# Scratch output of the second-norm Square pass, and carrier instructions for waits around the bn statistics and the FP6 quantise and dequantise steps

A Trainium2 kernel in raw Bass, reviewed for correctness before it was run.

## The reference

~~~python
import numpy as np
import jax
import jax.numpy as jnp
def _softmax(x, axis=-1):
    return jax.nn.softmax(x, axis=axis)
def _gelu(x):
    return jax.nn.gelu(x, approximate=True)
def _silu(x):
    return jax.nn.silu(x)
def _sigmoid(x):
    return jax.nn.sigmoid(x)
def _layernorm(x, axis=-1, eps=1e-05):
    m = jnp.mean(x, axis=axis, keepdims=True)
    v = jnp.var(x, axis=axis, keepdims=True)
    return (x - m) / jnp.sqrt(v + eps)
def _scatter_add(tgt, idx, src, axis=0):
    return tgt.at[idx].add(src)
def _segment_sum(src, seg, n):
    return jax.ops.segment_sum(src, seg, n)
kernel_name = 'mk_prb_d1_jaxref_r4_3993e7'
def setup_inputs(seed: int=0):
    np.random.seed(seed)
    _w = jnp.asarray
    def _L0_attn_setup():
        import jax, jax.numpy as jnp
        from jax import lax
        import numpy as np
        D_MODEL = 256
        EXPAND = 2
        D_INNER = D_MODEL * EXPAND
        D_STATE = 16
        D_CONV = 4
        DECAY = 0.95
        LN_EPS = 1e-05
        def _ssm_block(x, W_in, conv_w, conv_b, W_x, B_log, W_out, ln_g, ln_b):
            b, s, _ = x.shape
            d_inner = W_in.shape[0] // 2
            d_conv = conv_w.shape[-1]
            xz = jnp.einsum('bsd,ed->bse', x, W_in)
            x_inner, z = jnp.split(xz, 2, axis=-1)
            xc = jnp.transpose(x_inner, (0, 2, 1))
            conv = lax.conv_general_dilated(xc, conv_w, window_strides=(1,), padding=[(d_conv - 1, 0)], feature_group_count=d_inner)
            conv = conv + conv_b[None, :, None]
            x_conv = jax.nn.silu(jnp.transpose(conv, (0, 2, 1)))
            sp = jnp.einsum('bsd,nd->bsn', x_conv, W_x)
            _s_B, s_C = jnp.split(sp, 2, axis=-1)
            B = jnp.exp(B_log)
            def step(h, xt):
                h = DECAY * h + xt
                return (h, h)
            h0 = jnp.zeros((b, d_inner), dtype=x.dtype)
            _, h = lax.scan(step, h0, jnp.swapaxes(x_conv, 0, 1))
            h = jnp.swapaxes(h, 0, 1)
            y = h * jnp.einsum('bsn,dn->bsd', s_C, B)
            y = y * jax.nn.silu(z)
            y = jnp.einsum('bsd,od->bso', y, W_out)
            resid = x + y
            mu = jnp.mean(resid, axis=-1, keepdims=True)
            var = jnp.var(resid, axis=-1, keepdims=True)
            return (resid - mu) * lax.rsqrt(var + LN_EPS) * ln_g + ln_b
        key = jax.random.key(seed)
        ks = jax.random.split(key, 9)
        b, s = (4, 512)
        scale = 1.0 / np.sqrt(D_MODEL)
        inner_scale = 1.0 / np.sqrt(D_INNER)
        return {'x': jax.random.normal(ks[0], (b, s, D_MODEL), dtype=jnp.float32), 'W_in': jax.random.normal(ks[1], (2 * D_INNER, D_MODEL), dtype=jnp.float32) * scale, 'conv_w': jax.random.normal(ks[2], (D_INNER, 1, D_CONV), dtype=jnp.float32) * 0.5, 'conv_b': jax.random.normal(ks[3], (D_INNER,), dtype=jnp.float32) * 0.1, 'W_x': jax.random.normal(ks[4], (2 * D_STATE, D_INNER), dtype=jnp.float32) * inner_scale, 'B_log': jax.random.normal(ks[5], (D_INNER, D_STATE), dtype=jnp.float32) * 0.05, 'W_out': jax.random.normal(ks[6], (D_MODEL, D_INNER), dtype=jnp.float32) * inner_scale, 'ln_g': jnp.ones((D_MODEL,), dtype=jnp.float32), 'ln_b': jnp.zeros((D_MODEL,), dtype=jnp.float32)}
    _L0_attn_in = _L0_attn_setup()
    def _L0_ffn_setup():
        import jax, jax.numpy as jnp
        import numpy as np
        BLOCK_SIZE = 32
        FP6_E2M3_MAX = 7.5
        def _build_fp6_e2m3_grid():
            vals = set()
            for bits in range(64):
                s = bits >> 5 & 1
                e = bits >> 3 & 3
                m = bits & 7
                v = m / 8.0 if e == 0 else (1.0 + m / 8.0) * 2.0 ** (e - 1)
                vals.add(-v if s else v)
            return np.array(sorted(vals), dtype=np.float32)
        _GRID = jnp.asarray(_build_fp6_e2m3_grid())
        def _nearest_on_grid(x, grid):
            idx = jnp.clip(jnp.searchsorted(grid, x), 0, grid.shape[0] - 1)
            idx_lo = jnp.maximum(idx - 1, 0)
            v_hi = grid[idx]
            v_lo = grid[idx_lo]
            return jnp.where(jnp.abs(x - v_lo) <= jnp.abs(x - v_hi), v_lo, v_hi)
        def _mx_quantize(t, eps=1e-30):
            rows, K = t.shape
            blocks = t.reshape(rows, K // BLOCK_SIZE, BLOCK_SIZE)
            scales = jnp.maximum(jnp.max(jnp.abs(blocks), axis=-1) / FP6_E2M3_MAX, eps)
            q = _nearest_on_grid(blocks / scales[..., None], _GRID)
            return (q, scales)
        key = jax.random.key(seed)
        k1, k2, k3 = jax.random.split(key, 3)
        x = jax.random.normal(k1, (8, 2048, 256), dtype=jnp.float32)
        weight = jax.random.normal(k2, (256, 256), dtype=jnp.float32) * 0.02
        bias = jax.random.normal(k3, (256,), dtype=jnp.float32) * 0.02
        return {'x': x, 'weight': weight, 'bias': bias}
    _L0_ffn_in = _L0_ffn_setup()
    _d = {'L0_attn_x': _L0_attn_in['x'], 'L0_attn_W_in': _L0_attn_in['W_in'], 'L0_attn_conv_w': _L0_attn_in['conv_w'], 'L0_attn_conv_b': _L0_attn_in['conv_b'], 'L0_attn_W_x': _L0_attn_in['W_x'], 'L0_attn_B_log': _L0_attn_in['B_log'], 'L0_attn_W_out': _L0_attn_in['W_out'], 'L0_attn_ln_g': _L0_attn_in['ln_g'], 'L0_attn_ln_b': _L0_attn_in['ln_b'], 'L0_ffn_weight': _L0_ffn_in['weight'], 'L0_ffn_bias': _L0_ffn_in['bias']}
    _x0 = _d['L0_attn_x']
    _d['L0_attn_x'] = jax.random.normal(jax.random.fold_in(jax.random.key(seed), 1), (4, 1024, 256), dtype=_x0.dtype)
    del _x0
    return _d
def reference(L0_attn_x, L0_attn_W_in, L0_attn_conv_w, L0_attn_conv_b, L0_attn_W_x, L0_attn_B_log, L0_attn_W_out, L0_attn_ln_g, L0_attn_ln_b, L0_ffn_weight, L0_ffn_bias):
    def _L0_attn_ref(x, W_in, conv_w, conv_b, W_x, B_log, W_out, ln_g, ln_b):
        import jax, jax.numpy as jnp
        from jax import lax
        import numpy as np
        D_MODEL = 256
        EXPAND = 2
        D_INNER = D_MODEL * EXPAND
        D_STATE = 16
        D_CONV = 4
        DECAY = 0.95
        LN_EPS = 1e-05
        def _ssm_block(x, W_in, conv_w, conv_b, W_x, B_log, W_out, ln_g, ln_b):
            b, s, _ = x.shape
            d_inner = W_in.shape[0] // 2
            d_conv = conv_w.shape[-1]
            xz = jnp.einsum('bsd,ed->bse', x, W_in)
            x_inner, z = jnp.split(xz, 2, axis=-1)
            xc = jnp.transpose(x_inner, (0, 2, 1))
            conv = lax.conv_general_dilated(xc, conv_w, window_strides=(1,), padding=[(d_conv - 1, 0)], feature_group_count=d_inner)
            conv = conv + conv_b[None, :, None]
            x_conv = jax.nn.silu(jnp.transpose(conv, (0, 2, 1)))
            sp = jnp.einsum('bsd,nd->bsn', x_conv, W_x)
            _s_B, s_C = jnp.split(sp, 2, axis=-1)
            B = jnp.exp(B_log)
            def step(h, xt):
                h = DECAY * h + xt
                return (h, h)
            h0 = jnp.zeros((b, d_inner), dtype=x.dtype)
            _, h = lax.scan(step, h0, jnp.swapaxes(x_conv, 0, 1))
            h = jnp.swapaxes(h, 0, 1)
            y = h * jnp.einsum('bsn,dn->bsd', s_C, B)
            y = y * jax.nn.silu(z)
            y = jnp.einsum('bsd,od->bso', y, W_out)
            resid = x + y
            mu = jnp.mean(resid, axis=-1, keepdims=True)
            var = jnp.var(resid, axis=-1, keepdims=True)
            return (resid - mu) * lax.rsqrt(var + LN_EPS) * ln_g + ln_b
        return _ssm_block(x, W_in, conv_w, conv_b, W_x, B_log, W_out, ln_g, ln_b)
    def _L0_ffn_ref(x, weight, bias):
        import jax, jax.numpy as jnp
        import numpy as np
        BLOCK_SIZE = 32
        FP6_E2M3_MAX = 7.5
        def _build_fp6_e2m3_grid():
            vals = set()
            for bits in range(64):
                s = bits >> 5 & 1
                e = bits >> 3 & 3
                m = bits & 7
                v = m / 8.0 if e == 0 else (1.0 + m / 8.0) * 2.0 ** (e - 1)
                vals.add(-v if s else v)
            return np.array(sorted(vals), dtype=np.float32)
        _GRID = jnp.asarray(_build_fp6_e2m3_grid())
        def _nearest_on_grid(x, grid):
            idx = jnp.clip(jnp.searchsorted(grid, x), 0, grid.shape[0] - 1)
            idx_lo = jnp.maximum(idx - 1, 0)
            v_hi = grid[idx]
            v_lo = grid[idx_lo]
            return jnp.where(jnp.abs(x - v_lo) <= jnp.abs(x - v_hi), v_lo, v_hi)
        def _mx_quantize(t, eps=1e-30):
            rows, K = t.shape
            blocks = t.reshape(rows, K // BLOCK_SIZE, BLOCK_SIZE)
            scales = jnp.maximum(jnp.max(jnp.abs(blocks), axis=-1) / FP6_E2M3_MAX, eps)
            q = _nearest_on_grid(blocks / scales[..., None], _GRID)
            return (q, scales)
        batch_shape = x.shape[:-1]
        in_features = x.shape[-1]
        x2 = x.astype(jnp.float32).reshape(-1, in_features)
        w2 = weight.astype(jnp.float32)
        xq, xs = _mx_quantize(x2)
        wq, ws = _mx_quantize(w2)
        xd = (xq * xs[..., None]).reshape(x2.shape)
        wd = (wq * ws[..., None]).reshape(w2.shape)
        out = xd @ wd.T + bias
        return out.reshape(*batch_shape, -1)
    x = L0_attn_x
    xn = _layernorm(x, axis=-1)
    x = x + _L0_attn_ref(xn, L0_attn_W_in, L0_attn_conv_w, L0_attn_conv_b, L0_attn_W_x, L0_attn_B_log, L0_attn_W_out, L0_attn_ln_g, L0_attn_ln_b) + _L0_ffn_ref(xn, L0_ffn_weight, L0_ffn_bias)
    return x
_drawn_inputs = setup_inputs
def setup_inputs(seed=0):
    import zlib
    import numpy as np
    out = dict(_drawn_inputs(seed))
    spreads = {'L0_attn_ln_g': (1.0, 0.2), 'L0_attn_ln_b': (0.0, 0.1)}
    factors = {'L0_ffn_bias': 4.665}
    for name, (base, spread) in spreads.items():
        noise = np.random.default_rng([zlib.crc32(name.encode()), seed]).standard_normal(out[name].shape)
        drawn = base * np.exp(spread * noise) if base else spread * noise
        out[name] = jnp.asarray(drawn.astype(out[name].dtype))
    for name, factor in factors.items():
        out[name] = (out[name] * factor).astype(out[name].dtype)
    return out
~~~

## The kernel before

This version failed with a data race:

~~~text
RaceCondition: Single-core race (core 0)
WRITE(sq_out) without proper synchronization with prior op WRITE(sq_out) which is Activation instruction #76, but this WRITE is only synchronized with Activation instructions through #75.
Prior Instruction I-446 : ACT Activation wait:S[nmu2_ready]>=1 out=[dt.bfloat16@sq_out_set:[[256, 128], [1, 256]], dt.float32@ssq_set:[[8, 128], [1, 1]]] in=[dt.float32@rs_set:[[2048, 128], [1, 256]], dt.float32@nmu2_set:[[8, 128], [1, 1]], 1, 0] func=ActivationFunctionType.Square  update:S[sq_done]++1
Current Instruction I-447 : ACT Activation out=[dt.bfloat16@sq_out_set:[[256, 128], [1, 256]], dt.float32@ssq_set+1:[[8, 128], [1, 1]]] in=[dt.float32@rs_set+256:[[2048, 128], [1, 256]], dt.float32@nmu2_set+1:[[8, 128], [1, 1]], 1, 0] func=ActivationFunctionType.Square  update:S[sq_done]++1
~~~

~~~python
from contextlib import ExitStack
import numpy as np
import concourse.bass as bass
from concourse import mybir
F32 = mybir.dt.float32
F32R = mybir.dt.float32r
FP8 = mybir.dt.float8e4
U32 = mybir.dt.uint32
BF16 = mybir.dt.bfloat16
ALU = mybir.AluOpType
ACT = mybir.ActivationFunctionType
AX = mybir.AxisListType
P = 128
DECAY = 0.95
LN_EPS = 1e-5
FP6_MAX = 7.5
SCALE_EPS = 1e-30
BLOCK = 32
FP8_SHIFT = 64.0
YLO_POOL = (0, 2)
def wait(eng, sem, count):
    if isinstance(count, int) and count <= 0:
        return
    eng.wait_ge(sem, count)
def build(nc, x, w_in, conv_w, conv_b, w_x, b_log, w_out, ln_g, ln_b, ffn_w, ffn_b, out):
    NB, SEQ, DM = x.shape
    DI = w_in.shape[1] // 2
    NS = w_x.shape[2] // 2
    KM = DM // P
    NCH = DI // P
    NT = SEQ // P
    HT = NT // 2
    HALF = SEQ // 2
    TAPS = conv_w.shape[2]
    NBLK = DM // BLOCK
    LAST = NB - 1
    XS = 3
    with ExitStack() as ctx:
        def sb(name, shape, dt=F32):
            return ctx.enter_context(nc.sbuf_tensor(name, shape, dt))
        def ps(name, shape, dt=F32):
            return ctx.enter_context(nc.psum_tensor(name, shape, dt))
        def sem(name):
            return ctx.enter_context(nc.semaphore(name))
        ident = sb("ident", [P, P])
        ones_r = sb("ones_r", [P, P], F32R)
        w_in_hi = sb("w_in_hi", [P, KM, 2 * DI], F32R)
        w_in_lo = sb("w_in_lo", [P, KM, 2 * DI], F32R)
        w_out_hi = sb("w_out_hi", [P, NCH, DM], F32R)
        w_out_lo = sb("w_out_lo", [P, NCH, DM], F32R)
        w_ffn_hi = sb("w_ffn_hi", [P, KM, DM], F32R)
        w_ffn_lo = sb("w_ffn_lo", [P, KM, DM], F32R)
        w_x_t = sb("w_x_t", [P, NCH, 2 * NS])
        b_t = sb("b_t", [P, DI], F32R)
        b_mask = sb("b_mask", [P, 2])
        cw = sb("cw", [P, NCH, TAPS])
        cb = sb("cb", [P, NCH])
        g_row = sb("g_row", [P, DM])
        bias_hi = sb("bias_hi", [P, DM], F32R)
        bias_rows = sb("bias_rows", [P, DM], F32R)
        decay = sb("decay", [P, 1])
        minus_half = sb("minus_half", [P, NT])
        x_in = sb("x_in", [P, XS, NT, DM])
        mv = sb("mv", [P, NT, 2])
        bn6 = sb("bn6", [P, NT, 6])
        ve1 = sb("ve1", [P, NT])
        nm1 = sb("nm1", [P, NT])
        rstd1 = sb("rstd1", [P, XS, NT])
        nmr1 = sb("nmr1", [P, NT])
        rstd1_now = sb("rstd1_now", [P, NT])
        xn = sb("xn", [P, NT, DM])
        amax = sb("amax", [P, NT * NBLK])
        s64 = sb("s64", [P, NT * NBLK])
        sinv = sb("sinv", [P, NT * NBLK])
        xq8 = sb("xq8", [P, NT, DM], FP8)
        xn_hi = sb("xn_hi", [P, KM, SEQ], F32R)
        xn_lo = sb("xn_lo", [P, KM, SEQ], F32R)
        xd_hi = sb("xd_hi", [P, KM, SEQ], F32R)
        xd_lo = sb("xd_lo", [P, KM, SEQ], F32R)
        tap0 = sb("tap0", [P, 2, SEQ])
        xc = sb("xc", [P, NCH, SEQ])
        sz = sb("sz", [P, 2, SEQ])
        hy = sb("hy", [P, NCH, SEQ])
        y_hi = sb("y_hi", [P, NCH, SEQ], F32R)
        y_lo = sb("y_lo", [P, NCH, SEQ], F32R)
        s_hi = sb("s_hi", [P, SEQ], F32R)
        s_lo = sb("s_lo", [P, SEQ], F32R)
        rs = sb("rs", [P, NT, DM])
        fx = sb("fx", [P, NT, DM])
        rsum = sb("rsum", [P, NT])
        nmu2 = sb("nmu2", [P, NT])
        ssq = sb("ssq", [P, NT])
        ve2 = sb("ve2", [P, NT])
        rstd2 = sb("rstd2", [P, NT])
        nmr2 = sb("nmr2", [P, NT])
        sq_out = sb("sq_out", [P, DM], BF16)
        w_in_f = rs[:, :, :].rearrange("p (k a) n -> p k (a n)", k=KM)
        w_out_f = fx[:, 0:4, :]
        w_ffn_nat = fx[:, 4:6, :]
        w_tmp = fx[:, 6:8, :]
        w_tmp2 = hy[:, 2, 0:KM * DM].rearrange("p (a n) -> p a n", a=KM)
        bias_a = hy[:, 3, 0:DM]
        bias_b = hy[:, 3, DM:2 * DM]
        nwb = KM * NBLK
        w_amax, w_s64, w_inv = (hy[:, 3, 2 * DM + i * nwb:2 * DM + (i + 1) * nwb] for i in range(3))
        wq8 = hy[:, 3, 3 * DM:3 * DM + KM * DM // 4].bitcast(FP8).rearrange("p (a n) -> p a n", a=KM)
        b_exp = xc[:, 2, 0:DI]
        b_exp_lo = xc[:, 2, DI:2 * DI]
        w_x_f = xc[:, 3, 0:NCH * 2 * NS].rearrange("p (c n) -> p c n", c=NCH)
        slot = [ps(f"slot{i}", [P, SEQ]) for i in range(3)]
        obank = [ps(f"obank{i}", [P, 2 * DM]) for i in range(2)]
        in0_loaded = [sem(f"in0_loaded{i}") for i in range(2)]
        x_loaded = sem("x_loaded")
        w_in_loaded = [sem(f"w_in_loaded{k}") for k in range(KM)]
        w_out_loaded = sem("w_out_loaded")
        w_ffn_loaded = sem("w_ffn_loaded")
        w_x_loaded = sem("w_x_loaded")
        b_loaded = sem("b_loaded")
        conv_loaded = [sem(f"conv_loaded{i}") for i in range(2)]
        row_loaded = [sem(f"row_loaded{i}") for i in range(3)]
        stored = [sem(f"stored{i}") for i in range(2)]
        ident_ready = sem("ident_ready")
        const_ready = sem("const_ready")
        w_in_hi_ready = sem("w_in_hi_ready")
        w_in_lo_ready = sem("w_in_lo_ready")
        w_out_hi_ready = sem("w_out_hi_ready")
        w_out_lo_ready = sem("w_out_lo_ready")
        w_x_ready = sem("w_x_ready")
        b_exp_ready = sem("b_exp_ready")
        b_ready = sem("b_ready")
        wstep = sem("wstep")
        wd_ready = sem("wd_ready")
        wd_t_ready = sem("wd_t_ready")
        w_ffn_hi_ready = sem("w_ffn_hi_ready")
        w_ffn_lo_ready = sem("w_ffn_lo_ready")
        bias_ready = sem("bias_ready")
        bn_done = sem("bn_done")
        mv_done = sem("mv_done")
        nm1_ready = sem("nm1_ready")
        ve1_ready = sem("ve1_ready")
        rstd1_ready = sem("rstd1_ready")
        nmr1_ready = sem("nmr1_ready")
        rstd1_kept = sem("rstd1_kept")
        xn_ready = sem("xn_ready")
        amax_done = sem("amax_done")
        s64_ready = sem("s64_ready")
        sinv_ready = sem("sinv_ready")
        xq_ready = sem("xq_ready")
        xd_ready = sem("xd_ready")
        tn_ready = sem("tn_ready")
        td_ready = sem("td_ready")
        xn_hi_ready = sem("xn_hi_ready")
        xn_lo_ready = sem("xn_lo_ready")
        xd_hi_ready = sem("xd_hi_ready")
        xd_lo_ready = sem("xd_lo_ready")
        x_ready = sem("x_ready")
        z_ready = sem("z_ready")
        taps_ready = sem("taps_ready")
        tap2_done = sem("tap2_done")
        tap1_done = sem("tap1_done")
        conv_ready = sem("conv_ready")
        sz_ready = sem("sz_ready")
        xc_ready = sem("xc_ready")
        scan_done = sem("scan_done")
        hsz_ready = sem("hsz_ready")
        s_ready = sem("s_ready")
        s_hi_ready = sem("s_hi_ready")
        s_lo_ready = sem("s_lo_ready")
        cb_ready = sem("cb_ready")
        y_ready = sem("y_ready")
        y_hi_ready = sem("y_hi_ready")
        ylo_pool = sem("ylo_pool")
        ylo_dve = sem("ylo_dve")
        o_ready = sem("o_ready")
        r_done = sem("r_done")
        f_done = sem("f_done")
        nmu2_ready = sem("nmu2_ready")
        sq_done = sem("sq_done")
        ve2_ready = sem("ve2_ready")
        rstd2_ready = sem("rstd2_ready")
        nmr2_ready = sem("nmr2_ready")
        norm_ready = sem("norm_ready")
        scaled_ready = sem("scaled_ready")
        out_ready = sem("out_ready")
        NPOOL = len(YLO_POOL)
        YLO_DVE = [c for c in range(NCH) if c not in YLO_POOL]
        NDVE = len(YLO_DVE)
        SLOT_X = [1, 0, 0, 1]
        SLOT_Z = [2, 1, 2, 0]
        SLOT_TN = [2, 1]
        SLOT_TD = [0, 2]
        SLOT_S = 0
        SLOT_CB = [2, 1, 0, 2]
        def half(g):
            return slice(g * HALF, (g + 1) * HALF)
        def two_banks(i):
            return slot[i][:, :].rearrange("p (k t) -> p k t", k=KM)
        def blocks(ap):
            return ap.rearrange("p t (k e) -> p (t k) e", e=BLOCK)
        def per_block(ap):
            return ap.unsqueeze(2).broadcast_to([P, ap.shape[1], BLOCK])
        def every_batch(first, step):
            step(0)
            with first.Fori(1, LAST) as b:
                step(b)
            step(LAST)
        block = ctx.enter_context(nc.Block())
        @block.sync
        def _(sp):
            def x_tiles(b, t0, n):
                return x[b, t0 * P:(t0 + n) * P, :].rearrange("(t p) d -> p t d", p=P)
            for g in range(2):
                sp.dma_start(x_in[:, 0, g * HT:(g + 1) * HT, :], x_tiles(0, g * HT, HT)).then_inc(in0_loaded[g], 16)
            sp.dma_start(w_out_f, w_out.rearrange("(c p) o -> p c o", p=P)).then_inc(w_out_loaded, 16)
            for b in range(1, XS):
                sp.dma_start(x_in[:, b, :, :], x_tiles(b, 0, NT)).then_inc(x_loaded, 16)
                sp.wait_ge(x_loaded, 16 * b)
            def store(b):
                for g in range(2):
                    sp.wait_ge(out_ready, 2 * b + g + 1)
                    sp.dma_start(out[b, half(g), :].rearrange("(t p) d -> p t d", p=P),
                                 fx[:, g * HT:(g + 1) * HT, :]).then_inc(stored[g], 16)
            sp.wait_ge(f_done, NT)
            sp.dma_start(x_in[:, 0, :, :], x_tiles(XS, 0, NT)).then_inc(x_loaded, 16)
            with sp.Fori(0, NB) as b:
                store(b)
            for g in range(2):
                sp.wait_ge(stored[g], 16 * NB)
        @block.gpsimd
        def _(pool):
            pool.memset(ident[:, :], 0.0).then_inc(ident_ready, 1)
            pool.wait_ge(ident_ready, 1)
            pool.affine_select(out=ident[:, :], in_=ident[:, :], compare_op=ALU.not_equal, fill=1.0,
                               base=0, pattern=[[-1, P]], channel_multiplier=1).then_inc(ident_ready, 1)
            pool.memset(minus_half[:, :], -0.5).then_inc(const_ready, 1)
            pool.memset(decay[:, :], DECAY).then_inc(const_ready, 1)
            pool.wait_ge(const_ready, 2)
            def rstd_1(b):
                wait(pool, ve1_ready, b + 1)
                pool.tensor_tensor(rstd1_now[:, :], ve1[:, :], minus_half[:, :], ALU.pow).then_inc(rstd1_ready, 1)
                wait(pool, rstd1_ready, b + 1)
                wait(pool, xn_ready, NT * b)
                wait(pool, nm1_ready, b + 1)
                pool.tensor_tensor(nmr1[:, :], nm1[:, :], rstd1_now[:, :], ALU.mult).then_inc(nmr1_ready, 1)
                pool.tensor_copy(rstd1[:, b % XS, :], rstd1_now[:, :]).then_inc(rstd1_kept, 1)
            def conv_tap0(b, c):
                wait(pool, tap1_done, NCH * b + c + 1)
                n = SEQ - (TAPS - 1)
                pool.tensor_tensor(xc[:, c, TAPS - 1:], xc[:, c, TAPS - 1:], tap0[:, c % 2, 0:n],
                                   ALU.add).then_inc(conv_ready, 1)
            def gate(b, c):
                wait(pool, scan_done, NCH * b + c + 1)
                wait(pool, sz_ready, NCH * b + c + 1)
                pool.tensor_tensor(hy[:, c, :], hy[:, c, :], sz[:, c % 2, :], ALU.mult).then_inc(hsz_ready, 1)
            def y_low(b, c):
                wait(pool, y_hi_ready, NCH * b + c + 1)
                wait(pool, o_ready, NT * b)
                pool.tensor_tensor(y_lo[:, c, :], hy[:, c, :], y_hi[:, c, :].bitcast(F32),
                                   ALU.subtract).then_inc(ylo_pool, 1)
            def dequantise(b, g):
                wait(pool, xq_ready, 2 * b + g + 1)
                wait(pool, tn_ready, 2 * b + g + 1)
                pool.wait_ge(ident_ready, 2)
                nb = HT * NBLK
                pool.tensor_tensor(blocks(xn[:, g * HT:(g + 1) * HT, :]), blocks(xq8[:, g * HT:(g + 1) * HT, :]),
                                   per_block(s64[:, g * nb:(g + 1) * nb]), ALU.mult).then_inc(xd_ready, 1)
            def rstd_2(b, g):
                cols = slice(g * HT, (g + 1) * HT)
                wait(pool, ve2_ready, 2 * b + g + 1)
                wait(pool, norm_ready, NT * b)
                pool.tensor_tensor(rstd2[:, cols], ve2[:, cols], minus_half[:, 0:HT], ALU.pow).then_inc(rstd2_ready, 1)
                wait(pool, rstd2_ready, 2 * b + g + 1)
                pool.tensor_tensor(nmr2[:, cols], nmu2[:, cols], rstd2[:, cols], ALU.mult).then_inc(nmr2_ready, 1)
            def scale_g(b, g):
                cols = slice(g * HT, (g + 1) * HT)
                wait(pool, norm_ready, NT * b + HT * (g + 1))
                if isinstance(b, int) and b == 0 and g == 0:
                    pool.wait_ge(row_loaded[0], 16)
                pool.tensor_tensor(rs[:, cols, :], rs[:, cols, :],
                                   g_row[:, :].unsqueeze(1).broadcast_to([P, HT, DM]), ALU.mult).then_inc(scaled_ready, 1)
            rstd_1(0)
            for c in range(2):
                conv_tap0(0, c)
            for c in range(2):
                gate(0, c)
            for g in range(2):
                dequantise(0, g)
            def step(b):
                more = not isinstance(b, int) or b < LAST
                if more:
                    rstd_1(b + 1)
                for c in (2, 3):
                    conv_tap0(b, c)
                for c in (2, 3):
                    gate(b, c)
                for c in YLO_POOL:
                    y_low(b, c)
                if more:
                    for c in (0, 1):
                        conv_tap0(b + 1, c)
                    for c in (0, 1):
                        gate(b + 1, c)
                    for g in range(2):
                        dequantise(b + 1, g)
                for g in range(2):
                    rstd_2(b, g)
                for g in range(2):
                    scale_g(b, g)
            every_batch(pool, step)
        @block.scalar
        def _(act):
            for k in range(KM):
                act.dma_start(w_in_f[:, k, :], w_in[k * P:(k + 1) * P, :]).then_inc(w_in_loaded[k], 16)
            for j in range(8):
                act.dma_start(b_exp[j * NS:(j + 1) * NS, :], b_log).then_inc(b_loaded, 16)
            act.dma_start(cw[:, :, :], conv_w).then_inc(conv_loaded[0], 16)
            act.dma_start(cb[:, :], conv_b).then_inc(conv_loaded[1], 16)
            act.dma_start(w_x_f, w_x).then_inc(w_x_loaded, 16)
            act.dma_start(w_ffn_nat, ffn_w.rearrange("(a p) d -> p a d", p=P)).then_inc(w_ffn_loaded, 16)
            for i, (dst, src) in enumerate(((g_row[:, :], ln_g), (bias_a, ln_b), (bias_b, ffn_b))):
                act.dma_start(dst, src.rearrange("(a d) -> a d", a=1).broadcast_to([P, DM])).then_inc(row_loaded[i], 16)
            act.wait_ge(b_loaded, 16 * 8)
            act.activation(b_exp, b_exp, ACT.Exp).then_inc(b_exp_ready, 1)
            def normalise(b):
                wait(act, nmr1_ready, b + 1)
                wait(act, rstd1_kept, b + 1)
                wait(act, td_ready, 2 * b)
                for t in range(NT):
                    act.activation(xn[:, t, :], x_in[:, b % XS, t, :], ACT.Identity, bias=nmr1[:, t:t + 1],
                                   scale=rstd1[:, b % XS, t:t + 1]).then_inc(xn_ready, 1)
            def xn_high(b, g):
                wait(act, tn_ready, 2 * b + g + 1)
                wait(act, z_ready, NCH * b)
                act.activation(xn_hi[:, :, half(g)], two_banks(SLOT_TN[g]), ACT.Copy).then_inc(xn_hi_ready, 1)
            def xd_high(b, g):
                wait(act, td_ready, 2 * b + g + 1)
                wait(act, o_ready, NT * b)
                act.activation(xd_hi[:, :, half(g)], two_banks(SLOT_TD[g]), ACT.Copy).then_inc(xd_hi_ready, 1)
            def taps(b, c):
                wait(act, x_ready, NCH * b + c + 1)
                wait(act, s_ready, b)
                wait(act, scan_done, NCH * (b - 1) + c + 1)
                src = slot[SLOT_X[c]][:, :]
                act.activation(xc[:, c, :], src, ACT.Identity, bias=cb[:, c:c + 1],
                               scale=cw[:, c, TAPS - 1:TAPS]).then_inc(taps_ready, 1)
                wait(act, conv_ready, NCH * b + c - 1)
                act.activation(tap0[:, c % 2, :], src, ACT.Copy, scale=cw[:, c, 0:1]).then_inc(taps_ready, 1)
            def silu_z(b, c):
                wait(act, z_ready, NCH * b + c + 1)
                wait(act, hsz_ready, NCH * b + c - 1)
                act.activation(sz[:, c % 2, :], slot[SLOT_Z[c]][:, :], ACT.Silu).then_inc(sz_ready, 1)
            def silu_x(b, c):
                wait(act, conv_ready, NCH * b + c + 1)
                act.activation(xc[:, c, :], xc[:, c, :], ACT.Silu).then_inc(xc_ready, 1)
            def s_high(b):
                wait(act, s_ready, b + 1)
                wait(act, cb_ready, NCH * b)
                act.activation(s_hi[:, :], slot[SLOT_S][:, :], ACT.Copy).then_inc(s_hi_ready, 1)
            def y_high(b, c):
                wait(act, y_ready, NCH * b + c + 1)
                wait(act, o_ready, NT * b)
                act.activation(y_hi[:, c, :], hy[:, c, :], ACT.Copy).then_inc(y_hi_ready, 1)
            def squares(b, g):
                wait(act, nmu2_ready, 2 * b + g + 1)
                wait(act, ve2_ready, 2 * b)
                for t in range(g * HT, (g + 1) * HT):
                    act.activation(sq_out[:, :], rs[:, t, :], ACT.Square, bias=nmu2[:, t:t + 1],
                                   accum_out=ssq[:, t:t + 1]).then_inc(sq_done, 1)
            def norm_2(b, g):
                wait(act, nmr2_ready, 2 * b + g + 1)
                for t in range(g * HT, (g + 1) * HT):
                    act.activation(rs[:, t, :], rs[:, t, :], ACT.Identity, bias=nmr2[:, t:t + 1],
                                   scale=rstd2[:, t:t + 1]).then_inc(norm_ready, 1)
            for k in range(KM):
                act.wait_ge(w_in_loaded[k], 16)
                act.activation(w_in_hi[:, k, :], w_in_f[:, k, :], ACT.Copy).then_inc(w_in_hi_ready, 1)
            normalise(0)
            for g in range(2):
                xn_high(0, g)
            for i in range(2):
                act.wait_ge(conv_loaded[i], 16)
            taps(0, 0)
            taps(0, 1)
            silu_z(0, 0)
            silu_x(0, 0)
            silu_z(0, 1)
            silu_x(0, 1)
            act.wait_ge(w_x_loaded, 16)
            for i in range(2):
                act.activation(w_x_t[:, :, i * NS:(i + 1) * NS], w_x_f[:, :, NS:2 * NS], ACT.Copy).then_inc(w_x_ready, 1)
            act.wait_ge(w_out_loaded, 16)
            act.activation(w_out_hi[:, :, :], w_out_f, ACT.Copy).then_inc(w_out_hi_ready, 1)
            act.wait_ge(wd_t_ready, 1)
            act.activation(w_ffn_hi[:, :, :], obank[1][:, :].rearrange("p (c n) -> p c n", c=2),
                           ACT.Copy).then_inc(w_ffn_hi_ready, 1)
            for g in range(2):
                xd_high(0, g)
            def step(b):
                more = not isinstance(b, int) or b < LAST
                taps(b, 2)
                if more:
                    normalise(b + 1)
                taps(b, 3)
                silu_z(b, 2)
                silu_x(b, 2)
                silu_z(b, 3)
                silu_x(b, 3)
                if more:
                    for g in range(2):
                        xn_high(b + 1, g)
                s_high(b)
                for c in range(NCH):
                    y_high(b, c)
                if more:
                    taps(b + 1, 0)
                    taps(b + 1, 1)
                    silu_z(b + 1, 0)
                    silu_x(b + 1, 0)
                    silu_z(b + 1, 1)
                    silu_x(b + 1, 1)
                for g in range(2):
                    squares(b, g)
                for g in range(2):
                    norm_2(b, g)
                if more:
                    for g in range(2):
                        xd_high(b + 1, g)
            every_batch(act, step)
        @block.tensor
        def _(pe):
            def transpose(dst, src, n=P):
                return pe.transpose(dst, src, ident[0:n, 0:n])
            def split_product(dst, w_hi, w_lo, m_hi, m_lo, first, last):
                pe.matmul(dst, w_lo, m_hi, start=first, stop=False)
                pe.matmul(dst, w_hi, m_lo, start=False, stop=False)
                return pe.matmul(dst, w_hi, m_hi, start=False, stop=last)
            def transpose_x(b, g, slots, ready):
                for k in range(KM):
                    for t in range(HT):
                        mm = transpose(slot[slots[g]][:, k * HALF + t * P:k * HALF + (t + 1) * P],
                                       xn[:, g * HT + t, k * P:(k + 1) * P])
                mm.then_inc(ready, 1)
            def t_norm(b, g):
                wait(pe, xn_ready, NT * b + HT * (g + 1))
                transpose_x(b, g, SLOT_TN, tn_ready)
            def t_deq(b, g):
                wait(pe, xd_ready, 2 * b + g + 1)
                transpose_x(b, g, SLOT_TD, td_ready)
            def in_projection(slot_i, e0, ready):
                for g in range(2):
                    for k in range(KM):
                        w = slice(e0, e0 + P)
                        mm = split_product(slot[slot_i][:, half(g)], w_in_hi[:, k, w], w_in_lo[:, k, w],
                                           xn_hi[:, k, half(g)], xn_lo[:, k, half(g)], k == 0, k == KM - 1)
                mm.then_inc(ready, 1)
            def x_half(b, c):
                in_projection(SLOT_X[c], c * P, x_ready)
            def z_half(b, c):
                in_projection(SLOT_Z[c], DI + c * P, z_ready)
            def s_product(b):
                wait(pe, xc_ready, NCH * (b + 1))
                wait(pe, sz_ready, NCH * (b + 1))
                for g in range(2):
                    for c in range(NCH):
                        mm = pe.matmul(slot[SLOT_S][2 * NS * c:2 * NS * (c + 1), half(g)], w_x_t[:, c, :],
                                       xc[:, c, half(g)], start=True, stop=True)
                mm.then_inc(s_ready, 1)
            def cb_product(b, c):
                for g in range(2):
                    pe.matmul(slot[SLOT_CB[c]][:, half(g)], b_t[:, c * P:(c + 1) * P], s_lo[:, half(g)], start=True, stop=False)
                    mm = pe.matmul(slot[SLOT_CB[c]][:, half(g)], b_t[:, c * P:(c + 1) * P], s_hi[:, half(g)],
                                   start=False, stop=True)
                mm.then_inc(cb_ready, 1)
            def out_tile(b, t):
                wait(pe, f_done, NT * b + t - 1)
                tok = slice(t * P, (t + 1) * P)
                bank = obank[t % 2]
                pe.matmul(bank[:, DM:2 * DM], ones_r[:, :], bias_rows[:, :], start=True, stop=False)
                for k in range(KM):
                    split_product(bank[:, DM:2 * DM], xd_hi[:, k, tok], xd_lo[:, k, tok],
                                  w_ffn_hi[:, k, :], w_ffn_lo[:, k, :], False, k == KM - 1)
                for c in range(NCH):
                    mm = split_product(bank[:, 0:DM], y_hi[:, c, tok], y_lo[:, c, tok],
                                       w_out_hi[:, c, :], w_out_lo[:, c, :], c == 0, c == NCH - 1)
                mm.then_inc(o_ready, 1)
            pe.wait_ge(ident_ready, 2)
            t_norm(0, 0)
            t_norm(0, 1)
            pe.wait_ge(w_in_hi_ready, KM)
            pe.wait_ge(w_in_lo_ready, KM)
            pe.wait_ge(xn_lo_ready, 2)
            x_half(0, 0)
            x_half(0, 1)
            z_half(0, 0)
            pe.wait_ge(tap1_done, 1)
            z_half(0, 1)
            pe.wait_ge(wd_ready, 1)
            for k in range(KM):
                for a in range(KM):
                    mm = transpose(obank[1][:, k * DM + a * P:k * DM + (a + 1) * P], w_tmp[:, a, k * P:(k + 1) * P])
            mm.then_inc(wd_t_ready, 1)
            pe.wait_ge(tap1_done, 2)
            t_deq(0, 0)
            pe.wait_ge(sz_ready, 1)
            t_deq(0, 1)
            pe.wait_ge(w_x_ready, 2)
            pe.wait_ge(b_ready, 1)
            pe.wait_ge(w_out_lo_ready, 1)
            pe.wait_ge(w_ffn_lo_ready, 1)
            pe.wait_ge(bias_ready, 1)
            def step(b):
                more = not isinstance(b, int) or b < LAST
                wait(pe, xd_lo_ready, 2 * b + 1)
                x_half(b, 2)
                wait(pe, sz_ready, NCH * b + 2)
                x_half(b, 3)
                wait(pe, xd_lo_ready, 2 * b + 2)
                z_half(b, 2)
                wait(pe, tap1_done, NCH * b + 3)
                z_half(b, 3)
                if more:
                    wait(pe, sz_ready, NCH * b + 3)
                    t_norm(b + 1, 0)
                    wait(pe, tap1_done, NCH * b + 4)
                    t_norm(b + 1, 1)
                s_product(b)
                wait(pe, s_lo_ready, b + 1)
                if more:
                    wait(pe, xn_lo_ready, 2 * b + 4)
                cb_product(b, 0)
                cb_product(b, 1)
                cb_product(b, 2)
                wait(pe, y_ready, NCH * b + 1)
                cb_product(b, 3)
                if more:
                    wait(pe, y_ready, NCH * b + 2)
                    x_half(b + 1, 0)
                    wait(pe, y_ready, NCH * b + 3)
                    x_half(b + 1, 1)
                    wait(pe, y_ready, NCH * b + 4)
                    z_half(b + 1, 0)
                    wait(pe, tap1_done, NCH * b + 5)
                    z_half(b + 1, 1)
                wait(pe, y_hi_ready, NCH * (b + 1))
                wait(pe, ylo_pool, NPOOL * (b + 1))
                wait(pe, ylo_dve, NDVE * (b + 1))
                for t in range(NT):
                    out_tile(b, t)
                if more:
                    wait(pe, tap1_done, NCH * b + 6)
                    t_deq(b + 1, 0)
                    wait(pe, sz_ready, NCH * b + 5)
                    t_deq(b + 1, 1)
            every_batch(pe, step)
        @block.vector
        def _(dve):
            wsteps = [0]
            def chain(ins):
                wsteps[0] += 1
                ins.then_inc(wstep, 1)
                dve.wait_ge(wstep, wsteps[0])
            def stats(b):
                for t in range(NT):
                    if isinstance(b, int) and b == 0 and t % HT == 0:
                        dve.wait_ge(in0_loaded[t // HT], 16)
                    dve.bn_stats(bn6[:, t, :], x_in[:, b % XS, t, :]).then_inc(bn_done, 1)
                for t in range(NT):
                    wait(dve, bn_done, NT * b + t + 1)
                    dve.bn_aggr(mv[:, t, :], bn6[:, t, :]).then_inc(mv_done, 1)
                wait(dve, mv_done, NT * (b + 1))
                wait(dve, nmr1_ready, b)
                dve.tensor_scalar(nm1[:, :], mv[:, :, 0], -1.0, None, ALU.mult).then_inc(nm1_ready, 1)
                dve.tensor_scalar(ve1[:, :], mv[:, :, 1], LN_EPS, None, ALU.add).then_inc(ve1_ready, 1)
            def quantise(b, g):
                nb = HT * NBLK
                cols = slice(g * nb, (g + 1) * nb)
                src = blocks(xn[:, g * HT:(g + 1) * HT, :])
                n = 2 * b + g + 1
                wait(dve, xn_ready, NT * b + HT * (g + 1))
                dve.tensor_reduce(amax[:, cols], src, AX.X, ALU.max, apply_absolute_value=True).then_inc(amax_done, 1)
                wait(dve, amax_done, n)
                wait(dve, xd_ready, 2 * b)
                dve.tensor_scalar(s64[:, cols], amax[:, cols], FP8_SHIFT / FP6_MAX, FP8_SHIFT * SCALE_EPS,
                                  ALU.mult, ALU.max).then_inc(s64_ready, 1)
                wait(dve, s64_ready, n)
                dve.reciprocal(sinv[:, cols], s64[:, cols]).then_inc(sinv_ready, 1)
                wait(dve, sinv_ready, n)
                dve.wait_ge(ident_ready, 2)
                dve.tensor_tensor(blocks(xq8[:, g * HT:(g + 1) * HT, :]), src, per_block(sinv[:, cols]),
                                  ALU.mult, saturate=False).then_inc(xq_ready, 1)
            def xn_low(b, g):
                wait(dve, xn_hi_ready, 2 * b + g + 1)
                dve.tensor_tensor(xn_lo[:, :, half(g)], two_banks(SLOT_TN[g]), xn_hi[:, :, half(g)].bitcast(F32),
                                  ALU.subtract).then_inc(xn_lo_ready, 1)
            def xd_low(b, g):
                wait(dve, xd_hi_ready, 2 * b + g + 1)
                dve.tensor_tensor(xd_lo[:, :, half(g)], two_banks(SLOT_TD[g]), xd_hi[:, :, half(g)].bitcast(F32),
                                  ALU.subtract).then_inc(xd_lo_ready, 1)
            def conv(b, c):
                wait(dve, taps_ready, 2 * (NCH * b + c + 1))
                for k, done in ((TAPS - 2, tap2_done), (TAPS - 3, tap1_done)):
                    back = TAPS - 1 - k
                    dve.scalar_tensor_tensor(xc[:, c, back:], slot[SLOT_X[c]][:, 0:SEQ - back], cw[:, c, k:k + 1],
                                             xc[:, c, back:], ALU.mult, ALU.add).then_inc(done, 1)
                    if done is tap2_done:
                        wait(dve, tap2_done, NCH * b + c + 1)
            def scan(b, c):
                wait(dve, xc_ready, NCH * b + c + 1)
                wait(dve, y_hi_ready, NCH * b)
                wait(dve, ylo_pool, NPOOL * b)
                dve.tensor_tensor_scan(hy[:, c, :], decay[:, 0:1].broadcast_to([P, SEQ]), xc[:, c, :], 0.0,
                                       ALU.mult, ALU.add).then_inc(scan_done, 1)
            def s_low(b):
                wait(dve, s_hi_ready, b + 1)
                dve.tensor_tensor(s_lo[:, :], slot[SLOT_S][:, :], s_hi[:, :].bitcast(F32),
                                  ALU.subtract).then_inc(s_lo_ready, 1)
            def y_product(b, c):
                wait(dve, cb_ready, NCH * b + c + 1)
                wait(dve, hsz_ready, NCH * b + c + 1)
                dve.tensor_tensor(hy[:, c, :], slot[SLOT_CB[c]][:, :], hy[:, c, :], ALU.mult).then_inc(y_ready, 1)
            def y_low(b, c):
                wait(dve, y_hi_ready, NCH * b + c + 1)
                dve.tensor_tensor(y_lo[:, c, :], hy[:, c, :], y_hi[:, c, :].bitcast(F32),
                                  ALU.subtract).then_inc(ylo_dve, 1)
            def take_tile(b, t):
                wait(dve, o_ready, NT * b + t + 1)
                dve.scalar_tensor_tensor(rs[:, t, :], x_in[:, b % XS, t, :], rstd1[:, b % XS, t:t + 1],
                                         obank[t % 2][:, 0:DM], ALU.mult, ALU.add,
                                         accum_out=rsum[:, t:t + 1]).then_inc(r_done, 1)
                if t % HT == 0:
                    wait(dve, stored[t // HT], 16 * b)
                dve.tensor_tensor(fx[:, t, :], obank[t % 2][:, DM:2 * DM], x_in[:, b % XS, t, :],
                                  ALU.add).then_inc(f_done, 1)
            def mean_2(b, g):
                cols = slice(g * HT, (g + 1) * HT)
                wait(dve, r_done, NT * b + HT * (g + 1))
                dve.tensor_scalar(nmu2[:, cols], rsum[:, cols], -1.0 / DM, None, ALU.mult).then_inc(nmu2_ready, 1)
            def var_2(b, g):
                cols = slice(g * HT, (g + 1) * HT)
                wait(dve, sq_done, NT * b + HT * (g + 1))
                dve.tensor_scalar(ve2[:, cols], ssq[:, cols], 1.0 / DM, LN_EPS, ALU.mult, ALU.add).then_inc(ve2_ready, 1)
            def finish(b, g):
                cols = slice(g * HT, (g + 1) * HT)
                wait(dve, scaled_ready, 2 * b + g + 1)
                wait(dve, f_done, NT * b + HT * (g + 1))
                dve.tensor_tensor(fx[:, cols, :], fx[:, cols, :], rs[:, cols, :], ALU.add).then_inc(out_ready, 1)
            stats(0)
            for k in range(KM):
                dve.wait_ge(w_in_hi_ready, k + 1)
                dve.tensor_tensor(w_in_lo[:, k, :], w_in_f[:, k, :], w_in_hi[:, k, :].bitcast(F32),
                                  ALU.subtract).then_inc(w_in_lo_ready, 1)
            for g in range(2):
                xn_low(0, g)
            for i in range(2):
                dve.wait_ge(conv_loaded[i], 16)
            dve.wait_ge(const_ready, 2)
            conv(0, 0)
            conv(0, 1)
            scan(0, 0)
            scan(0, 1)
            for g in range(2):
                quantise(0, g)
            dve.wait_ge(w_ffn_loaded, 16)
            chain(dve.tensor_reduce(w_amax, blocks(w_ffn_nat), AX.X, ALU.max, apply_absolute_value=True))
            chain(dve.tensor_scalar(w_s64, w_amax, FP8_SHIFT / FP6_MAX, FP8_SHIFT * SCALE_EPS,
                                    ALU.mult, ALU.max))
            chain(dve.reciprocal(w_inv, w_s64))
            chain(dve.tensor_tensor(blocks(w_ffn_nat), blocks(w_ffn_nat), per_block(w_inv), ALU.mult))
            chain(dve.tensor_copy(wq8, w_ffn_nat, saturate=False))
            chain(dve.tensor_tensor(w_tmp, wq8, w_ffn_nat, ALU.subtract))
            chain(dve.tensor_scalar(w_tmp2.bitcast(U32), w_ffn_nat.bitcast(U32), 0x7F800000, None, ALU.bitwise_and))
            chain(dve.tensor_scalar(w_tmp2, w_tmp2, 1.0 / FP8_SHIFT, 1.0 / 16.0, ALU.max, ALU.mult))
            chain(dve.tensor_tensor(w_tmp, w_tmp, w_tmp2, ALU.is_equal))
            chain(dve.tensor_tensor(w_tmp, w_tmp, w_tmp2, ALU.mult))
            chain(dve.scalar_tensor_tensor(w_tmp, w_tmp, -2.0, wq8, ALU.mult, ALU.add))
            dve.tensor_tensor(blocks(w_tmp), blocks(w_tmp), per_block(w_s64), ALU.mult).then_inc(wd_ready, 1)
            dve.wait_ge(ident_ready, 2)
            for i in range(2):
                ins = dve.tensor_reduce(b_mask[:, i:i + 1], ident[:, :].rearrange("p (j h n) -> p j h n", j=4, h=2)[:, :, i, :],
                                        AX.XY, ALU.add)
            chain(ins)
            dve.wait_ge(b_exp_ready, 1)
            chain(dve.tensor_copy(b_t[:, :], b_exp))
            chain(dve.tensor_tensor(b_exp_lo, b_exp, b_t[:, :].bitcast(F32), ALU.subtract))
            chain(dve.tensor_scalar(b_exp_lo, b_exp_lo, b_mask[:, 1:2], None, ALU.mult))
            dve.scalar_tensor_tensor(b_t[:, :], b_t[:, :].bitcast(F32), b_mask[:, 0:1], b_exp_lo,
                                     ALU.mult, ALU.add).then_inc(b_ready, 1)
            dve.wait_ge(w_out_hi_ready, 1)
            dve.tensor_tensor(w_out_lo[:, :, :], w_out_f, w_out_hi[:, :, :].bitcast(F32),
                              ALU.subtract).then_inc(w_out_lo_ready, 1)
            dve.wait_ge(w_ffn_hi_ready, 1)
            dve.tensor_tensor(w_ffn_lo[:, :, :], obank[1][:, :].rearrange("p (c n) -> p c n", c=2),
                              w_ffn_hi[:, :, :].bitcast(F32), ALU.subtract).then_inc(w_ffn_lo_ready, 1)
            dve.wait_ge(row_loaded[1], 16)
            dve.wait_ge(row_loaded[2], 16)
            chain(dve.memset(w_tmp2[:, 0, 0:P], 1.0))
            dve.tensor_copy(ones_r[:, :], w_tmp2[:, 0, 0:P])
            chain(dve.tensor_tensor(bias_a, bias_a, bias_b, ALU.add))
            chain(dve.tensor_copy(bias_hi[:, :], bias_a))
            chain(dve.tensor_tensor(bias_b, bias_a, bias_hi[:, :].bitcast(F32), ALU.subtract))
            chain(dve.tensor_scalar(bias_b, bias_b, ident[:, 1:2], None, ALU.mult))
            dve.scalar_tensor_tensor(bias_rows[:, :], bias_hi[:, :].bitcast(F32), ident[:, 0:1], bias_b,
                                     ALU.mult, ALU.add).then_inc(bias_ready, 1)
            for g in range(2):
                xd_low(0, g)
            def step(b):
                more = not isinstance(b, int) or b < LAST
                if more:
                    wait(dve, x_loaded, 16 * (b + 1))
                    stats(b + 1)
                conv(b, 2)
                conv(b, 3)
                scan(b, 2)
                scan(b, 3)
                if more:
                    for g in range(2):
                        xn_low(b + 1, g)
                s_low(b)
                for c in range(NCH):
                    y_product(b, c)
                for c in YLO_DVE:
                    y_low(b, c)
                if more:
                    conv(b + 1, 0)
                    conv(b + 1, 1)
                    scan(b + 1, 0)
                    scan(b + 1, 1)
                    for g in range(2):
                        quantise(b + 1, g)
                for g in range(2):
                    for t in range(g * HT, (g + 1) * HT):
                        take_tile(b, t)
                    mean_2(b, g)
                for g in range(2):
                    var_2(b, g)
                for g in range(2):
                    finish(b, g)
                if more:
                    for g in range(2):
                        xd_low(b + 1, g)
            every_batch(dve, step)
_INS = ["L0_attn_x", "L0_attn_W_in", "L0_attn_conv_w", "L0_attn_conv_b", "L0_attn_W_x", "L0_attn_B_log",
        "L0_attn_W_out", "L0_attn_ln_g", "L0_attn_ln_b", "L0_ffn_weight", "L0_ffn_bias"]
def kernel(**inputs):
    import concourse.bacc as bacc
    from concourse.bass_utils import run_bass_kernel_spmd
    nc = bacc.Bacc("TRN2", target_bir_lowering=False, num_devices=1)
    arrays, args = {}, []
    own = {
        "L0_attn_W_in": lambda a: a.T,
        "L0_attn_W_out": lambda a: a.T,
        "L0_attn_B_log": lambda a: a.T,
        "L0_attn_W_x": lambda a: a.T.reshape(-1, P, a.shape[0]).transpose(1, 0, 2),
        "L0_attn_conv_w": lambda a: a.reshape(-1, P, a.shape[2]).transpose(1, 0, 2),
        "L0_attn_conv_b": lambda a: a.reshape(-1, P).T,
    }
    for name in _INS:
        a = np.asarray(inputs[name])
        a = np.ascontiguousarray(own[name](a)) if name in own else np.ascontiguousarray(a)
        arrays[name] = a
        args.append(nc.dram_tensor(name, a.shape, mybir.dt.from_np(a.dtype), kind="ExternalInput").ap())
    y = nc.dram_tensor("y", arrays["L0_attn_x"].shape, F32, kind="ExternalOutput").ap()
    build(nc, *args, y)
    r = run_bass_kernel_spmd(nc, [arrays], core_ids=[0])
    return r.results[0]["y"]
~~~

## The change

The Square pass of the second layer norm needs only its accumulated sums, so its elementwise output is discarded. The change gives each of the eight token tiles its own 256-column slice of `tap0`, which is idle at that point, instead of one shared bf16 scratch tile. It also places one small DVE memset before the `bn_aggr` group and one small Pool multiply before each dequantise, so that these carry the waits. In `quantise` the `sinv_ready` wait becomes the last one before the product.

~~~diff
--- before.py
+++ after.py
@@ -5,9 +5,8 @@
 F32 = mybir.dt.float32
 F32R = mybir.dt.float32r
 FP8 = mybir.dt.float8e4
 U32 = mybir.dt.uint32
-BF16 = mybir.dt.bfloat16
 ALU = mybir.AluOpType
 ACT = mybir.ActivationFunctionType
 AX = mybir.AxisListType
 P = 128
@@ -92,9 +91,11 @@
         ssq = sb("ssq", [P, NT])
         ve2 = sb("ve2", [P, NT])
         rstd2 = sb("rstd2", [P, NT])
         nmr2 = sb("nmr2", [P, NT])
-        sq_out = sb("sq_out", [P, DM], BF16)
+        held_pool = sb("held_pool", [P, 1])
+        held_dve = sb("held_dve", [P, 1])
+        sq_out = tap0[:, :, :].rearrange("p a (t n) -> p (a t) n", n=DM)
         w_in_f = rs[:, :, :].rearrange("p (k a) n -> p k (a n)", k=KM)
         w_out_f = fx[:, 0:4, :]
         w_ffn_nat = fx[:, 4:6, :]
         w_tmp = fx[:, 6:8, :]
@@ -145,8 +146,9 @@
         amax_done = sem("amax_done")
         s64_ready = sem("s64_ready")
         sinv_ready = sem("sinv_ready")
         xq_ready = sem("xq_ready")
+        held_done = sem("held_done")
         xd_ready = sem("xd_ready")
         tn_ready = sem("tn_ready")
         td_ready = sem("td_ready")
         xn_hi_ready = sem("xn_hi_ready")
@@ -259,9 +261,11 @@
                                    ALU.subtract).then_inc(ylo_pool, 1)
             def dequantise(b, g):
                 wait(pool, xq_ready, 2 * b + g + 1)
                 wait(pool, tn_ready, 2 * b + g + 1)
-                pool.wait_ge(ident_ready, 2)
+                wait(pool, held_done, 2 * b + g)
+                pool.tensor_tensor(held_pool[:, :], minus_half[:, 0:1], minus_half[:, 0:1],
+                                   ALU.mult).then_inc(held_done, 1)
                 nb = HT * NBLK
                 pool.tensor_tensor(blocks(xn[:, g * HT:(g + 1) * HT, :]), blocks(xq8[:, g * HT:(g + 1) * HT, :]),
                                    per_block(s64[:, g * nb:(g + 1) * nb]), ALU.mult).then_inc(xd_ready, 1)
             def rstd_2(b, g):
@@ -363,9 +367,9 @@
             def squares(b, g):
                 wait(act, nmu2_ready, 2 * b + g + 1)
                 wait(act, ve2_ready, 2 * b)
                 for t in range(g * HT, (g + 1) * HT):
-                    act.activation(sq_out[:, :], rs[:, t, :], ACT.Square, bias=nmu2[:, t:t + 1],
+                    act.activation(sq_out[:, t, :], rs[:, t, :], ACT.Square, bias=nmu2[:, t:t + 1],
                                    accum_out=ssq[:, t:t + 1]).then_inc(sq_done, 1)
             def norm_2(b, g):
                 wait(act, nmr2_ready, 2 * b + g + 1)
                 for t in range(g * HT, (g + 1) * HT):
@@ -563,10 +567,11 @@
                 for t in range(NT):
                     if isinstance(b, int) and b == 0 and t % HT == 0:
                         dve.wait_ge(in0_loaded[t // HT], 16)
                     dve.bn_stats(bn6[:, t, :], x_in[:, b % XS, t, :]).then_inc(bn_done, 1)
+                wait(dve, bn_done, NT * (b + 1))
+                dve.memset(held_dve[:, :], 0.0)
                 for t in range(NT):
-                    wait(dve, bn_done, NT * b + t + 1)
                     dve.bn_aggr(mv[:, t, :], bn6[:, t, :]).then_inc(mv_done, 1)
                 wait(dve, mv_done, NT * (b + 1))
                 wait(dve, nmr1_ready, b)
                 dve.tensor_scalar(nm1[:, :], mv[:, :, 0], -1.0, None, ALU.mult).then_inc(nm1_ready, 1)
@@ -583,10 +588,10 @@
                 dve.tensor_scalar(s64[:, cols], amax[:, cols], FP8_SHIFT / FP6_MAX, FP8_SHIFT * SCALE_EPS,
                                   ALU.mult, ALU.max).then_inc(s64_ready, 1)
                 wait(dve, s64_ready, n)
                 dve.reciprocal(sinv[:, cols], s64[:, cols]).then_inc(sinv_ready, 1)
+                dve.wait_ge(ident_ready, 2)
                 wait(dve, sinv_ready, n)
-                dve.wait_ge(ident_ready, 2)
                 dve.tensor_tensor(blocks(xq8[:, g * HT:(g + 1) * HT, :]), src, per_block(sinv[:, cols]),
                                   ALU.mult, saturate=False).then_inc(xq_ready, 1)
             def xn_low(b, g):
                 wait(dve, xn_hi_ready, 2 * b + g + 1)
~~~

## The check

The check is the build for the chip, then a run in the instruction-level simulator with its race detector on. The run must end, and the outputs must be finite and agree with the reference within bounds. The ways it can end:

A. it passes
B. a data race: two accesses to the same memory (SBUF, PSUM or DRAM) that nothing orders, a PSUM bank conflict among them
C. a semaphore race: a wait that different increments can meet, or an increment or clear that is not ordered with a wait and can change what the wait sees
D. deadlock or hang: instructions wait on each other for ever, whether the build finds the cycle, the simulator stops, or the run times out
E. NaN or inf turns up in an output or on the way
F. wrong values: finite, but they differ from the reference by more than the check allows
G. a read of memory that was never written or still holds another tile's data, or an access out of bounds
H. the build refuses the kernel: no space, an operand or instruction that the hardware rules do not allow, or a check of the builder such as low-precision accumulation
I. the chip stops the program with an error

## The review, before the run

**`tap0` as Square scratch (highest risk).** `tap0` is [128, 2, 1024] fp32. The view `"p a (t n) -> p (a t) n"` merges strides 1024 and 256 (count 4) into eight uniform slices, and NT is 8. Each `sq_out[:, t, :]` is therefore distinct, and the reported write-after-write between consecutive Squares is gone. `ssq` columns were already distinct.

New hazards come from the buffer's first owners.
- Before the Squares of batch b, ACT runs `taps(b+1, 0)` and `taps(b+1, 1)`, and Pool reads both halves in `conv_tap0`. ACT then passes `silu_x(b+1, 1)`, which waits `conv_ready >= 4(b+1)+2`, so both Pool reads are finished.
- ACT's own `tap0` writes are covered by the same wait, through `taps_ready`, DVE `conv`, `tap1_done`, Pool and `conv_ready`.
- In the last batch no next taps run, and `silu_x(3, 3)` waits `conv_ready >= 16`.
- Afterwards `taps(b+1, 2)` rewrites half 0. Before that, `norm_2(b, 1)` waited `nmr2_ready >= 2b+2`, which follows `ve2_ready` and `sq_done >= 8b+8`. All eight Squares are complete.

**`held_dve`.** The memset has no increment. The following `bn_aggr` instructions increment `mv_done`, and DVE waits `8(b+1)` on it, so the next batch's memset is ordered. The earlier report counts order "through #75", a per-engine watermark. `ones_r` already relies on this: its copy has no increment, and PE reads it after `bias_ready`. The single wait `bn_done >= 8(b+1)` covers all eight `bn6` rows.

**`held_pool`.** Before `dequantise(b, g)` exactly 2b+g increments exist, and the wait is `held_done >= 2b+g`. It is a self-wait on earlier work and cannot block. `minus_half` is covered by `const_ready`. The removed `ident_ready` wait guarded nothing in this step. The `xq_ready` and `tn_ready` waits remain ahead of the product on the in-order queue.

**`quantise`.** Both waits are still there, in swapped order. `reciprocal` to product remains ordered by `sinv_ready`.

**Code after the old stopping point.**
- `rs`: `take_tile`, then `nmu2_ready`, Square, `norm_2`, `norm_ready`, `scale_g`, `scaled_ready`, `finish`. The next `take_tile` follows DVE's `tap2_done` self-wait in `conv(b+1, 2)`, so `finish` has retired.
- `fx`: `take_tile` waits `stored[t // HT] >= 16*b` at t = 0 and 4. `finish` waits `f_done`, and the store waits `out_ready >= 2b+g+1`. Only one store per `stored[g]` is in flight.
- `x_in[:, 0]` is reloaded for batch 3 after `f_done >= 8`. `x_loaded` reaches 48, as `stats(3)` needs.
- `rstd1` slot 0 is rewritten for batch 3 after `ve1_ready >= 4`, long after batch 0's `take_tile`.
- `ssq`, `nmu2`, `ve2`, `rstd2` and `nmr2`: rewrites follow `ve2_ready >= 2b`, `scaled_ready` or `norm_ready >= 8b`.

**PSUM.** Three two-bank slots and two one-bank outputs fill eight banks. Each slot change has a wait: `x_half(b,2)` on `xd_lo_ready`, `z_half(b,3)` on `tap1_done >= 4b+3`, and `cb_product(b,3)` on `y_ready >= 4b+1`. `out_tile` waits `f_done >= 8b+t-1`, which releases tile t-2 of the same bank. The FFN group is complete before the second group's `start=True` clears the bank's bits.

**Deadlock.** The loop was followed for b = 1, 2 and 3. `dequantise(b+1)` on Pool needs `quantise(b+1)`, which DVE issues before `take_tile(b)`. `squares` waits only on `mean_2` and on `var_2` of the batch before. No cycle was found.

**Space and build.** A 512-byte tile is replaced by two [128, 1] tiles, so SBUF use falls. `BF16` has no remaining user. Register-valued waits before three-dimensional `tensor_tensor` already exist in `scale_g` and `xd_low`.

**Numerics.** The discarded output is now fp32 and the accumulated sum is unchanged. The dropped constant mean in `rs` cancels in the second norm. FP6 values divided by 64 fit the fp8 grid.

**Least trust.** The `Fori` trips with `b % XS` addressing lie past the point where the old run stopped. A detector that widened these accesses to the whole of `x_in` or `rstd1` could report a false conflict.

A 0.76, B 0.10, C 0.02, D 0.03, E 0.01, F 0.04, G 0.01, H 0.02, I 0.01

Forecast: A.

## The result

The version passed the check.

## Why

**The reported conflict.** The earlier run named two Squares that wrote the same bytes: I-446 and I-447 both have `sq_out_set` as output, and the second was "only synchronized with Activation instructions through #75". Nothing in `squares` makes one Square wait for the one before it. The new version leaves the waits in `squares` alone and removes the overlap. `tap0[:, :, :].rearrange("p a (t n) -> p (a t) n", n=DM)` gives 2 × 4 = 8 slices of 256 fp32 columns, and t runs from 0 to 7.

The index has to be t over the whole batch. With `t % HT` (not run), tile 4 would reuse tile 0's slice. The second group waits on `nmu2_ready >= 2*b + 2` and on `ve2_ready >= 2*b`; `mean_2` does not wait on `sq_done`, and that `ve2_ready` count belongs to the batch before, so the same kind of race would return.

**The borrowed buffer.** `tap0` belongs to the convolution.
- Before the Squares of batch b, ACT has passed `silu_x(b+1, 1)`, whose wait is `conv_ready >= 4(b+1) + 2`. Pool's two reads of `tap0` are then done. ACT's own writes are also ordered, through `taps_ready`, `tap1_done` and `conv_ready`.
- In the last batch `silu_x(3, 3)` waits for 16.
- Before ACT writes `tap0` again in `taps(b+1, 2)`, `norm_2(b, 1)` has waited on `nmr2_ready`. That follows `ve2_ready`, and `var_2` waited `sq_done >= 8*b + 8`.
- From batch to batch, `wait(act, ve2_ready, 2*b)` gives the same guarantee.

Placing `squares` ahead of `silu_x(b+1, 1)` would deadlock (not run): `squares` waits on `nmu2_ready`, and DVE issues `mean_2(b, 0)` after `scan(b+1, 1)`, which waits for that Silu's `xc_ready`.

**Space.** The declared tiles come to about 210,980 bytes per partition now, before padding. The page "SBUF — State Buffer" of the Trainium skill gives about 208 KiB usable, or 212,992 bytes. Eight separate bf16 slices would need 4,096 bytes and would exceed that figure (not run). Borrowing an idle buffer avoids this.

**The added small instructions.** `held_pool` is rewritten on each call. `wait(pool, held_done, 2 * b + g)` asks for exactly the increments already issued, so it orders the rewrite and cannot block. One less would leave two consecutive writes unordered: between the two calls, `xq_ready` for g = 1 does not depend on the first call of that batch.

`held_dve` has no increment of its own. The later `bn_aggr` instructions increment `mv_done`, and DVE waits for `NT * (b + 1)`. The same reliance on a later increment exists for `ones_r`, and the earlier run got past it. PE reads `ones_r` in `out_tile`, which must finish before `nmu2_ready` can reach 1. The single wait `bn_done >= NT * (b + 1)` is at least as strict as each of the eight waits it replaces.

**Beyond the old stopping point.** The passing run settles the rest of batch 0, the two `Fori` trips and the last batch: the `b % XS` addressing, the reload of `x_in[:, 0]` after `f_done`, the stores and the numerical bounds.

**Not settled.** The earlier run had already crossed `stats(0)`, `quantise(0, g)` and `dequantise(0, g)` in their old form without a report. No run shows whether the `held_*` instructions or the swapped waits were needed, because none has the `sq_out` change alone. How near the values lie to the bounds is not shown.

## On a chip

Nothing shown ran on a chip. By the page "ScalarE: Activation LUTs" of the Trainium skill, `Exp` and `Silu` come from piecewise cubic tables with a limited accuracy per function; nothing shown says whether the simulator reproduces those tables, so the error against the reference may differ there.

## The review in hindsight

The forecast was right. The deciding step was to treat `tap0` as a buffer with earlier owners. The review found Pool's reads and ACT's own writes, closed them with `conv_ready >= 4(b+1)+2` ahead of the Squares, and closed the next write with `sq_done >= 8b+8` reached through `norm_2`. It also counted the eight slices rather than trusting the `rearrange`.

One argument could have been stronger. For `held_dve` the review said that "`ones_r` already relies on this", but did not add that the earlier run had executed the matmuls reading `ones_r` before it stopped. That turns an analogy in the code into evidence from a run.

Its least-trusted place, the `b % XS` addressing inside `Fori`, was a fair choice because the earlier run stopped in batch 0; the pass closes it for the simulator.

## What to carry to other kernels

When a race on a scratch output is cured by giving each instruction its own slice, check that the index stays distinct over every group that no wait separates. When the slices come from a buffer with another job, find that buffer's last reader and writer before the borrow and its next reader or writer after it, and name the wait for each. A first race report clears only the code that had already run, so everything behind it needs a fresh reading.
